# Causal-attention phase: PSUM banks reassigned between output accumulation and row-max tiles, with part of a later iteration's max work moved forward on the tensor engine

A Trainium2 kernel in raw Bass, reviewed for correctness before it was run.

## The reference

~~~python
import numpy as np
import jax
import jax.numpy as jnp
def _softmax(x, axis=-1):
    return jax.nn.softmax(x, axis=axis)
def _gelu(x):
    return jax.nn.gelu(x, approximate=True)
def _silu(x):
    return jax.nn.silu(x)
def _sigmoid(x):
    return jax.nn.sigmoid(x)
def _layernorm(x, axis=-1, eps=1e-05):
    m = jnp.mean(x, axis=axis, keepdims=True)
    v = jnp.var(x, axis=axis, keepdims=True)
    return (x - m) / jnp.sqrt(v + eps)
def _scatter_add(tgt, idx, src, axis=0):
    return tgt.at[idx].add(src)
def _segment_sum(src, seg, n):
    return jax.ops.segment_sum(src, seg, n)
kernel_name = 'mk_seq_preln_d1_jaxref_r4_7a21b0'
def setup_inputs(seed: int=0):
    np.random.seed(seed)
    _w = jnp.asarray
    def _L0_attn_setup():
        import jax, jax.numpy as jnp
        import numpy as np
        N_EMBD = 256
        N_HEAD = 16
        HEAD = N_EMBD // N_HEAD
        key = jax.random.key(seed)
        ks = jax.random.split(key, 6)
        B, S = (4, 512)
        scale = 1.0 / np.sqrt(N_EMBD)
        return {'x': jax.random.normal(ks[0], (B, S, N_EMBD), dtype=jnp.float32), 'Wq': jax.random.normal(ks[1], (N_EMBD, N_EMBD), dtype=jnp.float32) * scale, 'Wk': jax.random.normal(ks[2], (N_EMBD, N_EMBD), dtype=jnp.float32) * scale, 'Wv': jax.random.normal(ks[3], (N_EMBD, N_EMBD), dtype=jnp.float32) * scale, 'Wo': jax.random.normal(ks[4], (N_EMBD, N_EMBD), dtype=jnp.float32) * scale, 'bo': jnp.zeros((N_EMBD,), dtype=jnp.float32)}
    _L0_attn_in = _L0_attn_setup()
    def _L0_ffn_setup():
        import jax, jax.numpy as jnp
        import numpy as np
        INT8_MAX = 127.0
        def _absmax_scale(x, axes):
            amax = jnp.max(jnp.abs(x), axis=axes, keepdims=True)
            return jnp.maximum(amax, 1e-12) / INT8_MAX
        key = jax.random.key(seed)
        k1, k2 = jax.random.split(key)
        lhs = jax.random.normal(k1, (4, 2048, 256), dtype=jnp.float32)
        rhs = jax.random.normal(k2, (256, 256), dtype=jnp.float32)
        return {'lhs': lhs, 'rhs': rhs}
    _L0_ffn_in = _L0_ffn_setup()
    _d = {'L0_attn_x': _L0_attn_in['x'], 'L0_attn_Wq': _L0_attn_in['Wq'], 'L0_attn_Wk': _L0_attn_in['Wk'], 'L0_attn_Wv': _L0_attn_in['Wv'], 'L0_attn_Wo': _L0_attn_in['Wo'], 'L0_attn_bo': _L0_attn_in['bo'], 'L0_ffn_rhs': _L0_ffn_in['rhs']}
    _x0 = _d['L0_attn_x']
    _d['L0_attn_x'] = jax.random.normal(jax.random.fold_in(jax.random.key(seed), 1), (4, 2048, 256), dtype=_x0.dtype)
    del _x0
    return _d
def reference(L0_attn_x, L0_attn_Wq, L0_attn_Wk, L0_attn_Wv, L0_attn_Wo, L0_attn_bo, L0_ffn_rhs):
    def _L0_attn_ref(x, Wq, Wk, Wv, Wo, bo):
        import jax, jax.numpy as jnp
        import numpy as np
        N_EMBD = 256
        N_HEAD = 16
        HEAD = N_EMBD // N_HEAD
        B, S, _ = x.shape
        def split_heads(t):
            return t.reshape(B, S, N_HEAD, HEAD).transpose(0, 2, 1, 3)
        q = split_heads(x @ Wq)
        k = split_heads(x @ Wk)
        v = split_heads(x @ Wv)
        scores = jnp.einsum('bhqd,bhkd->bhqk', q, k) * HEAD ** (-0.5)
        causal = jnp.tril(jnp.ones((S, S), dtype=bool))
        scores = jnp.where(causal, scores, -jnp.inf)
        weights = jax.nn.softmax(scores, axis=-1)
        out = jnp.einsum('bhqk,bhkd->bhqd', weights, v)
        out = out.transpose(0, 2, 1, 3).reshape(B, S, N_EMBD)
        return out @ Wo + bo
    def _L0_ffn_ref(lhs, rhs):
        import jax, jax.numpy as jnp
        import numpy as np
        INT8_MAX = 127.0
        def _absmax_scale(x, axes):
            amax = jnp.max(jnp.abs(x), axis=axes, keepdims=True)
            return jnp.maximum(amax, 1e-12) / INT8_MAX
        lhs_scale = _absmax_scale(lhs, (2,))
        rhs_scale = _absmax_scale(rhs, (0,))
        q_lhs = jnp.clip(jnp.round(lhs / lhs_scale), -INT8_MAX, INT8_MAX).astype(jnp.int8)
        q_rhs = jnp.clip(jnp.round(rhs / rhs_scale), -INT8_MAX, INT8_MAX).astype(jnp.int8)
        acc = jax.lax.dot_general(q_lhs, q_rhs, (((2,), (0,)), ((), ())), preferred_element_type=jnp.int32)
        return acc.astype(jnp.float32) * lhs_scale * rhs_scale
    x = L0_attn_x
    x = x + _L0_attn_ref(_layernorm(x, axis=-1), L0_attn_Wq, L0_attn_Wk, L0_attn_Wv, L0_attn_Wo, L0_attn_bo)
    x = x + _L0_ffn_ref(_layernorm(x, axis=-1), L0_ffn_rhs)
    return x
_drawn_inputs = setup_inputs
def setup_inputs(seed=0):
    import zlib
    import numpy as np
    out = dict(_drawn_inputs(seed))
    spreads = {'L0_attn_bo': (0.0, 0.1)}
    factors = {}
    for name, (base, spread) in spreads.items():
        noise = np.random.default_rng([zlib.crc32(name.encode()), seed]).standard_normal(out[name].shape)
        drawn = base * np.exp(spread * noise) if base else spread * noise
        out[name] = jnp.asarray(drawn.astype(out[name].dtype))
    for name, factor in factors.items():
        out[name] = (out[name] * factor).astype(out[name].dtype)
    return out
~~~

## The kernel before

This version passed the check below.

Parts that the change does not touch are left out, as marked.

~~~python
import concourse.bass as bass
from concourse import mybir
from contextlib import ExitStack
F32 = mybir.dt.float32
BF16 = mybir.dt.bfloat16
ALU = mybir.AluOpType
ACT = mybir.ActivationFunctionType
AX = mybir.AxisListType
B, S, D = 4, 2048, 256
H, DH = 16, 16
P = 128
TOK = B * S
CH = 512
NCH = S // CH
TPC = CH // P
KC = D // P
G = 4
NG = H // G
ITS = B * NG
NT = S // P
PARTS = 3
TERMS = [(0, 0), (0, 1), (1, 0), (1, 1), (0, 2), (2, 0)]
ROWS = DH * len(TERMS)
STACK = ROWS + PARTS
NEG = -3.0e38
EPS = 1e-5
MAGIC = 12582912.0
SCALE = float(DH) ** -0.5
def chunk_pairs():
    return [(a, k) for k in reversed(range(NCH)) for a in reversed(range(k, NCH))]
MAX_ITEMS = [(h, a * TPC + t, k) for a, k in chunk_pairs() for t in range(TPC) for h in range(G)]
STEPS = [(c, kb) for c in reversed(range(NCH)) for kb in range(TPC * (c + 1))]
NMAX = len(MAX_ITEMS) + 2
NSTEP = len(STEPS)
LAG = 2
PRING = 4
def step_cols(c, kb):
    return max(0, kb - TPC * c) * P
def over_batches(eng, body):
    with eng.Fori(0, B - 1) as b:
        body(b, False)
    body(B - 1, True)
def hold(eng, sem, value, passed):
    eng.wait_ge(sem, value)
    eng.sem_inc(passed, 1)
def build(nc, x, Wq, Wk, Wv, Wo, bo, Wf, out):
    x_t = x.rearrange("b s d -> (b s) d")
    out_t = out.rearrange("b s d -> (b s) d")
    def dram(name, shape, dt):
        return nc.dram_tensor(name, shape, dt, kind="Internal").ap()
    qk_d = [dram("q_parts", (PARTS, B * D, S), BF16), dram("k_parts", (PARTS, B * D, S), BF16)]
    v_d = dram("v_ones", (ITS, P, NT, G * 32), F32)
    u_d = dram("unnormalised", (ITS * G, 32, S), F32)
    r_d = dram("inverse_sums", (ITS * G, S), F32)
    with ExitStack() as ctx:
        passed = {e: ctx.enter_context(nc.semaphore(f"passed_{e}")) for e in ("sp", "pool", "dve")}
        PS = ctx.enter_context(nc.psum_tensor("psum", [P, 8, 512], F32))
        identf = ctx.enter_context(nc.sbuf_tensor("identf", [P, P], F32))
        identb = ctx.enter_context(nc.sbuf_tensor("identb", [P, P], BF16))
        mask = ctx.enter_context(nc.sbuf_tensor("mask", [P, CH], F32))
        eps = ctx.enter_context(nc.sbuf_tensor("eps", [P, 1], F32))
        constants(nc, passed, identf, identb, mask, eps)
        project(nc, passed, x_t, Wq, Wk, Wv, qk_d, v_d, PS, identf, eps)
        attend(nc, passed, qk_d, v_d, u_d, r_d, PS, identb, mask)
        finish(nc, passed, x_t, Wo, bo, Wf, u_d, r_d, out_t, PS, identf, identb, eps)
def constants(nc, passed, identf, identb, mask, eps):
    with ExitStack() as ctx:
        set_ = ctx.enter_context(nc.semaphore("c_set"))
        done = ctx.enter_context(nc.semaphore("c_done"))
        block = ctx.enter_context(nc.Block())
        @block.gpsimd
        def _(pool):
            nc.gpsimd.memset(identf[:], 0.0).then_inc(set_, 1)
            nc.gpsimd.memset(identb[:], 0.0).then_inc(set_, 1)
            nc.gpsimd.memset(mask[:], 0.0).then_inc(set_, 1)
            nc.gpsimd.memset(eps[:], EPS).then_inc(done, 1)
            hold(pool, set_, 3, passed["pool"])
            for m in (identf, identb):
                nc.gpsimd.affine_select(out=m[:], in_=m[:], compare_op=ALU.not_equal, fill=1.0, base=0,
                                        pattern=[[-1, P]], channel_multiplier=1).then_inc(done, 1)
            nc.gpsimd.affine_select(out=mask[:, CH - P:], in_=mask[:, CH - P:], compare_op=ALU.is_ge, fill=NEG,
                                    base=0, pattern=[[-1, P]], channel_multiplier=1).then_inc(done, 1)
            hold(pool, done, 4, passed["pool"])
def project(nc, passed, x_t, Wq, Wk, Wv, qk_d, v_d, PS, identf, eps):
    ctx = ExitStack()
    with ctx:
        def sb(name, shape, dt=F32):
            return ctx.enter_context(nc.sbuf_tensor(name, shape, dt))
        def sem(name):
            return ctx.enter_context(nc.semaphore(name))
# ... lines 91 to 97 left out
        rstd = [sb(f"rstd{s}", [P, TPC]) for s in range(2)]
        part = [[sb(f"part{s}{i}", [P, 2, KC, CH], BF16) for i in range(PARTS)] for s in range(2)]
        rest = [sb(f"rest{s}", [P, 2, KC, CH]) for s in range(2)]
        vst = [sb(f"vst{s}", [P, TPC, H, 32]) for s in range(2)]
# ... lines 102 to 119 left out
        STORES = 2 * PARTS + NG
        block = ctx.enter_context(nc.Block())
        def ahead(b, c, k):
            return b + (c + k) // NCH, (c + k) % NCH
        @block.sync
        def _(sp):
# ... lines 126 to 128 left out
            for s in range(2):
                sp.sem_inc(stored[s], 16)
            hold(sp, ones_set, 2, passed["sp"])
            load(0, 0)
# ... lines 133 to 135 left out
            def batch(b, last):
                for c in range(NCH):
                    n, s = b * NCH + c, c % 2
                    if not (last and c + 2 >= NCH):
                        hold(sp, xn_ready, n + 1, passed["sp"])
                        load(*ahead(b, c, 2))
                    hold(sp, lo_ready, n * 2 + 2, passed["sp"])
                    for i in range(2):
                        for p in range(PARTS):
                            sp.dma_start(qk_d[i][p, bass.ds(b * D, D), c * CH:(c + 1) * CH]
                                         .rearrange("(o r) t -> r o t", r=P),
# ... lines 147 to 157 left out
        def _(dve):
# ... lines 159 to 187 left out
            for s in range(2):
                nc.vector.memset(vst[s][:, :, :, DH:32], 1.0).then_inc(ones_set, 1)
            dve.sem_inc(rest_ready, 2)
            layernorm(0, 0)
            def batch(b, last):
                for c in range(NCH):
                    if not (last and c + 1 >= NCH):
                        layernorm(*ahead(b, c, 1))
                    split(b, c)
            over_batches(dve, batch)
        @block.scalar
        def _(act):
# ... lines 200 to 203 left out
            def take_xT(b, c):
                n, s = b * NCH + c, c % 2
                act.wait_ge(v_ready, n)
                act.wait_ge(tposed, n + 3)
                nc.scalar.copy(xnT[s][:], PS[:, 0:2, :]).then_inc(xT_ready, 1)
            act.sem_inc(v_staged, 1)
            root(0, 0)
            act.wait_ge(tposed, 3)
            nc.scalar.copy(xnT[0][:], PS[:, 0:2, :]).then_inc(xT_ready, 1)
            def batch(b, last):
                for c in range(NCH):
                    n, s = b * NCH + c, c % 2
                    more = not (last and c + 1 >= NCH)
                    if more:
                        root(*ahead(b, c, 1))
                    act.wait_ge(stored[s], (b * 2 + c // 2) * (16 * STORES) + 16)
                    for i in range(2):
                        act.wait_ge(qk_ready, n * 2 + i + 1)
                        nc.scalar.copy(part[s][0][:, i], PS[:, 2 + 2 * i:4 + 2 * i, :]).then_inc(hi_ready, 1)
                    if more:
                        take_xT(*ahead(b, c, 1))
                    for i in range(2):
                        act.wait_ge(rest_ready, n * 2 + i + 3)
                        nc.scalar.copy(part[s][1][:, i], rest[s][:, i]).then_inc(mid_ready, 1)
                    act.wait_ge(v_ready, n + 2)
                    nc.scalar.copy(vst[s][:, :, :, 0:DH],
                                   PS[:, 6:8, :].rearrange("p b (t h d) -> p (b t) h d", h=H, d=DH)
                                   ).then_inc(v_staged, 1)
            over_batches(act, batch)
        @block.tensor
        def _(pe):
            def transpose(b, c):
                n, s = b * NCH + c, c % 2
                pe.wait_ge(xn_ready, n + 1)
                for f in range(KC):
                    for t in range(TPC):
                        i = nc.tensor.transpose(PS[:, f, t * P:(t + 1) * P], xn[s][:, t, f * P:(f + 1) * P],
                                                identf[:])
                i.then_inc(tposed, 1)
            pe.sem_inc(tposed, 2)
            pe.sem_inc(v_ready, 1)
            transpose(0, 0)
            pe.wait_ge(w_in, 48)
            def batch(b, last):
                for c in range(NCH):
                    n, s = b * NCH + c, c % 2
                    pe.wait_ge(xT_ready, n + 1)
                    for i in range(2):
                        pe.wait_ge(rest_ready, n * 2 + i + 1)
                        for o in range(KC):
                            for k in range(KC):
                                m = nc.tensor.matmul(PS[:, 2 + 2 * i + o, :], w[i][:, k, o * P:(o + 1) * P],
                                                     xnT[s][:, k, :], start=k == 0, stop=k == KC - 1)
                        m.then_inc(qk_ready, 1)
                    if not (last and c + 1 >= NCH):
                        transpose(*ahead(b, c, 1))
                    pe.wait_ge(v_staged, n + 1)
                    for t in range(TPC):
                        for k in range(KC):
                            m = nc.tensor.matmul(PS[:, 6 + t // 2, (t % 2) * D:(t % 2 + 1) * D],
                                                 xnT[s][:, k, t * P:(t + 1) * P], w[2][:, k, :],
                                                 start=k == 0, stop=k == KC - 1)
                    m.then_inc(v_ready, 1)
            over_batches(pe, batch)
def attend(nc, passed, qk_d, v_d, u_d, r_d, PS, identb, mask):
    ctx = ExitStack()
    SN = G * S // P
    with ctx:
        def sb(name, shape, dt=F32):
            return ctx.enter_context(nc.sbuf_tensor(name, shape, dt))
        def sem(name):
            return ctx.enter_context(nc.semaphore(name))
        Q = [sb(f"Q{p}", [STACK, G, S], BF16) for p in range(2)]
        K = [sb(f"K{p}", [STACK, G, S], BF16) for p in range(2)]
        V = [sb(f"V{p}", [P, NT, G * 32]) for p in range(2)]
        prob = [sb(f"prob{s}", [P, G, CH]) for s in range(PRING)]
        ust = [sb(f"ust{s}", [P, CH]) for s in range(2)]
        junk = [sb(f"junk{s}", [P, CH], BF16) for s in range(3)]
        pmax = sb("pmax", [P, G, NT, NCH])
        negm = sb("negm", [P, 2, 2 * NT])
        negr = sb("negr", [P, 2, 2 * NT])
        mparts = sb("mparts", [P, 2, PARTS, 2 * NT], BF16)
        sums = sb("sums", [P, SN])
        inv = sb("inv", [P, SN])
        mT = sb("mT", [PARTS * 2 * NT, 2, P], BF16)
        chunk_in = [[sem(f"chunk_in{p}{c}") for c in range(NCH)] for p in range(2)]
        init = sem("init")
        mrows_in = sem("mrows_in")
        sums_in = sem("sums_in")
        inv_ready = sem("inv_ready")
        r_stored = sem("r_stored")
        s_ready = sem("s_ready")
        exp_done = sem("exp_done")
        masked = sem("masked")
        p_free = sem("p_free")
        u_ready = sem("u_ready")
        u_staged = sem("u_staged")
        u_stored = [sem(f"u_stored{s}") for s in range(2)]
        mx_ready = sem("mx_ready")
        mx_free = sem("mx_free")
        comb = sem("comb")
        mp_ready = sem("mp_ready")
        mT_ready = sem("mT_ready")
        LOADS = 2 * len(TERMS) + 1
        COMB = 4
        MROWS = 16 * 2 * PARTS
        block = ctx.enter_context(nc.Block())
        RING = 3
        SB, UB, MB = 0, RING, RING + 2
        NS = NSTEP * G
        def score_slot(p, i):
            return ((1 - p) * NS + i) % RING
        def last_user(p, i):
            n = (1 - p) * NS + i
            back = next(b for b in range(1, 2 * RING) if (n - b) % (2 * NS) % RING == score_slot(p, i))
            return i - back
        def iterations(eng, body, pairs=ITS // 2 - 1):
            body(0, 0)
            with eng.Fori(0, pairs) as j:
                body(j, 1)
                body(j + 1, 0)
            for it in range(2 * pairs + 1, ITS):
                body(it // 2, it % 2)
        def exists(j, p, k):
            return not isinstance(j, int) or 0 <= 2 * j + p + k < ITS
        def before(j, p):
            return (j, 0) if p == 1 else (j - 1, 1)
        def after(j, p):
            return (j, 1) if p == 0 else (j + 1, 0)
        @block.sync
        def _(sp):
            def load(j, p, c):
                it = j * 2 + p
                cols = slice(c * CH, (c + 1) * CH)
                for st, i in ((Q[p], 0), (K[p], 1)):
                    for t, term in enumerate(TERMS):
                        sp.dma_start(st[t * DH:(t + 1) * DH, :, cols],
                                     qk_d[i][term[i], bass.ds(it * (G * DH), G * DH), cols]
                                     .rearrange("(h d) t -> d h t", d=DH)).then_inc(chunk_in[p][c], 16)
                sp.dma_start(V[p][:, c * TPC:(c + 1) * TPC, :],
                             v_d[bass.ds(it, 1), :, c * TPC:(c + 1) * TPC, :]
                             .rearrange("o p k d -> (o p) k d")).then_inc(chunk_in[p][c], 16)
            def max_rows(j, p):
                it = j * 2 + p
                hold(sp, mT_ready, it + 1, passed["sp"])
                for a in range(2):
                    for i in range(PARTS):
                        sp.dma_start(Q[p][ROWS + i:ROWS + i + 1, 2 * a:2 * a + 2, :]
                                     .rearrange("p h (q n) -> p (h q) n", n=P),
                                     mT[i * 2 * NT:(i + 1) * 2 * NT, a, :]).then_inc(mrows_in, 16)
            def sums_to(it):
                hold(sp, r_stored, it * 16 + 16, passed["sp"])
                sp.dma_start(sums[:], u_d[bass.ds(it * G, G), DH, :].rearrange("h (a n) -> h a n", n=SN)
                             ).then_inc(sums_in, 16)
            def inverses_from(it):
                hold(sp, inv_ready, it + 1, passed["sp"])
                sp.dma_start(r_d[bass.ds(it * G, G), :].rearrange("h (a n) -> (h a) n", n=SN),
                             inv[:]).then_inc(r_stored, 16)
            sp.sem_inc(r_stored, 16)
            for s in range(2):
                sp.sem_inc(u_stored[s], 16)
            for p in range(2):
                for c in reversed(range(NCH)):
                    load(0, p, c)
            max_rows(0, 0)
            def body(j, p):
                it = j * 2 + p
                for ci, c in enumerate(reversed(range(NCH))):
                    hold(sp, u_staged, it * NCH + ci + 3, passed["sp"])
                    sp.dma_start(u_d[bass.ds(it * G, G), :, c * CH:(c + 1) * CH].rearrange("h r t -> (h r) t"),
                                 ust[ci % 2][:]).then_inc(u_stored[ci % 2], 16)
                    if exists(j, p, 2):
                        load(j + 1, p, c)
                    if ci == 0 and exists(j, p, -1):
                        for s in range(2):
                            hold(sp, u_stored[s], it * 32 + 16, passed["sp"])
                        sums_to(it - 1)
                    if ci == 1:
                        if exists(j, p, -1):
                            inverses_from(it - 1)
                        if exists(j, p, 1):
                            max_rows(*after(j, p))
            iterations(sp, body, ITS // 2 - 2)
            for s in range(2):
                hold(sp, u_stored[s], 16 + ITS * NCH // 2 * 16, passed["sp"])
            sums_to(ITS - 1)
            inverses_from(ITS - 1)
            hold(sp, r_stored, ITS * 16 + 16, passed["sp"])
        @block.tensor
        def _(pe):
            def max_tile(j, p, k):
                it = j * 2 + p
                pe.wait_ge(mx_free, it * NMAX + k + 1)
                bank = PS[:, MB + k % RING, :]
                if k >= len(MAX_ITEMS):
                    a = k - len(MAX_ITEMS)
                    if a == 0:
                        pe.wait_ge(mp_ready, it + 1)
                    nc.tensor.transpose(bank.bitcast(BF16)[0:PARTS * 2 * NT, 0:P],
                                        mparts[:, a].rearrange("p x q -> p (x q)"), identb[:]
                                        ).then_inc(mx_ready, 1)
                    return
                h, qt, kc = MAX_ITEMS[k]
                if k % (G * TPC) == 0:
                    for c in {qt // TPC, kc}:
                        pe.wait_ge(chunk_in[p][c], (j + 1) * (16 * LOADS))
                n = CH if kc < qt // TPC else (qt % TPC + 1) * P
                nc.tensor.matmul(bank[:, 0:n], Q[p][0:ROWS, h, qt * P:(qt + 1) * P],
                                 K[p][0:ROWS, h, kc * CH:kc * CH + n], start=True, stop=True
                                 ).then_inc(mx_ready, 1)
            def values(j, p, k):
                it = j * 2 + p
                c, kb = STEPS[k]
                lo = step_cols(c, kb)
                ci = NCH - 1 - c
                if kb == 0:
                    pe.wait_ge(u_staged, it * NCH + ci + 1)
                pe.wait_ge(exp_done, it * NS + (k + 1) * G + RING)
                if kb >= TPC * c:
                    pe.wait_ge(masked, it * NT + ci * TPC + kb - TPC * c + 1)
                last = kb == TPC * (c + 1) - 1
                for h in range(G):
                    m = nc.tensor.matmul(PS[32 * h:32 * h + 32, UB + ci % 2, lo:CH], V[p][:, kb, 32 * h:32 * h + 32],
                                         prob[k % PRING][:, h, 0:CH - lo], start=kb == 0, stop=last,
                                         skip_group_check=True)
                m.then_inc(p_free, 1)
            spread = 35
            cols = [CH - step_cols(*s) for s in STEPS]
            cost = [70 + (CH if k < q // TPC else (q % TPC + 1) * P) for h, q, k in MAX_ITEMS]
            upto = [sum(sum(cost[:n + 1]) * sum(cols[:spread]) <= sum(cost) * sum(cols[:k + 1])
                        for n in range(len(cost))) for k in range(NSTEP)]
            def body(j, p):
                it = j * 2 + p
                nj, np_ = after(j, p)
                more = exists(j, p, 1)
                pe.wait_ge(mrows_in, it * MROWS + MROWS)
                if not more:
                    for c in range(NCH):
                        pe.wait_ge(chunk_in[p][c], (j + 1) * (16 * LOADS))
                done = 0
                for k, (c, kb) in enumerate(STEPS):
                    todo = list(range(done, upto[k])) if more else []
                    done = upto[k]
                    if more and k == spread + 1:
                        todo += range(len(MAX_ITEMS), NMAX)
                    lo = step_cols(c, kb)
                    for h in range(G):
                        i = k * G + h
                        pe.wait_ge(exp_done, it * NS + last_user(p, i) + 1 + RING)
                        nc.tensor.matmul(PS[:, SB + score_slot(p, i), 0:CH - lo], K[p][:, h, kb * P:(kb + 1) * P],
                                         Q[p][:, h, c * CH + lo:(c + 1) * CH], start=True, stop=True
                                         ).then_inc(s_ready, 1)
                        if todo:
                            max_tile(nj, np_, todo.pop(0))
                        if h == 1:
                            if k >= LAG:
                                values(j, p, k - LAG)
                            elif exists(j, p, -1):
                                values(*before(j, p), NSTEP + k - LAG)
                    for i in todo:
                        max_tile(nj, np_, i)
                if not more:
                    for k in range(NSTEP - LAG, NSTEP):
                        values(j, p, k)
            pe.sem_inc(p_free, PRING)
            pe.wait_ge(init, 3)
            for k in range(NMAX):
                max_tile(0, 0, k)
            iterations(pe, body)
        @block.scalar
        def _(act):
            act.sem_inc(exp_done, RING)
            act.sem_inc(u_staged, 2)
            ends = [k for k, (c, kb) in enumerate(STEPS) if kb == TPC * (c + 1) - 1]
            def take(j, p, ci):
                it = j * 2 + p
                act.wait_ge(p_free, it * NSTEP + PRING + ends[ci] + 1)
                act.wait_ge(u_stored[ci % 2], it * 32 + ci // 2 * 16 + 16)
                nc.scalar.copy(ust[ci % 2][:], PS[:, UB + ci % 2, :]).then_inc(u_staged, 1)
            def body(j, p):
                it = j * 2 + p
                for k, (c, kb) in enumerate(STEPS):
                    n = CH - step_cols(c, kb)
                    act.wait_ge(p_free, it * NSTEP + k + 1)
                    for h in range(G):
                        i = k * G + h
                        act.wait_ge(s_ready, it * NS + i + 1)
                        nc.scalar.activation(prob[k % PRING][:, h, 0:n], PS[:, SB + score_slot(p, i), 0:n],
                                             ACT.Exp, scale=SCALE).then_inc(exp_done, 1)
                    if k - LAG in ends:
                        take(j, p, ends.index(k - LAG))
                    if k == LAG - 1 and exists(j, p, -1):
                        take(*before(j, p), NCH - 1)
                if not exists(j, p, 1):
                    take(j, p, NCH - 1)
            iterations(act, body)
        @block.gpsimd
        def _(pool):
            for p in range(2):
                nc.gpsimd.memset(K[p][ROWS:STACK, :, :], 1.0).then_inc(init, 1)
            def body(j, p):
                it = j * 2 + p
                for k, (c, kb) in enumerate(STEPS):
                    if kb < TPC * c:
                        continue
                    hold(pool, exp_done, it * NS + (k + 1) * G + RING, passed["pool"])
                    d = prob[k % PRING][:, :, 0:P]
                    nc.gpsimd.affine_select(out=d, in_=d, compare_op=ALU.is_ge, fill=0.0, base=0,
                                            pattern=[[0, G], [1, P]], channel_multiplier=-1).then_inc(masked, 1)
            iterations(pool, body)
        @block.vector
        def _(dve):
            def invert(it):
                dve.wait_ge(sums_in, it * 16 + 16)
                dve.wait_ge(r_stored, it * 16 + 16)
                nc.vector.reciprocal(inv[:], sums[:]).then_inc(inv_ready, 1)
            def maxima(j, p, sums_of=None):
                it = j * 2 + p
                n_diag = 0
                for k, (h, qt, kc) in enumerate(MAX_ITEMS):
                    if sums_of is not None and k == len(MAX_ITEMS) * 5 // 8:
                        invert(sums_of)
                    if kc < qt // TPC:
                        dve.wait_ge(mx_ready, it * NMAX + k + 1)
                    else:
                        hold(dve, mx_ready, it * NMAX + k + 1, passed["dve"])
                    bank = PS[:, MB + k % RING, :]
                    o = pmax[:, h, qt, kc:kc + 1]
                    if kc < qt // TPC:
                        nc.vector.tensor_reduce(o, bank, axis=AX.X, op=ALU.max).then_inc(mx_free, 1)
                    else:
                        n = (qt % TPC + 1) * P
                        nc.vector.tensor_tensor_reduce(out=junk[n_diag % 3][:, 0:n], in0=bank[:, 0:n],
                                                       in1=mask[:, CH - n:CH], scale=1.0, scalar=NEG, op0=ALU.add,
                                                       op1=ALU.max, accum_out=o).then_inc(mx_free, 1)
                        n_diag += 1
                dve.wait_ge(mx_free, it * NMAX + len(MAX_ITEMS) + RING)
                neg = negm[:].rearrange("p a q -> p (a q)")
                nc.vector.tensor_reduce(neg, pmax[:].rearrange("p h q c -> p (h q) c"), axis=AX.X, op=ALU.max,
                                        negate=True).then_inc(comb, 1)
                dve.wait_ge(comb, it * COMB + 1)
                nc.vector.tensor_copy(mparts[:, :, 0, :], negm[:]).then_inc(comb, 1)
                dve.wait_ge(comb, it * COMB + 2)
                nc.vector.tensor_tensor(negr[:], negm[:], mparts[:, :, 0, :], ALU.subtract).then_inc(comb, 1)
                dve.wait_ge(comb, it * COMB + 3)
                nc.vector.tensor_copy(mparts[:, :, 1, :], negr[:]).then_inc(comb, 1)
                dve.wait_ge(comb, it * COMB + 4)
                nc.vector.tensor_tensor(mparts[:, :, 2, :], negr[:], mparts[:, :, 1, :],
                                        ALU.subtract).then_inc(mp_ready, 1)
                if exists(j, p, -1):
                    dve.wait_ge(mrows_in, it * MROWS)
                for a in range(2):
                    k = len(MAX_ITEMS) + a
                    dve.wait_ge(mx_ready, it * NMAX + k + 1)
                    i = nc.vector.tensor_copy(mT[:, a, :],
                                              PS[:, MB + k % RING, :].bitcast(BF16)[0:PARTS * 2 * NT, 0:P])
                    i.then_inc(mx_free, 1)
                dve.wait_ge(mx_free, it * NMAX + NMAX + RING)
                dve.sem_inc(mT_ready, 1)
            dve.sem_inc(mx_free, RING)
            nc.vector.memset(pmax[:], NEG).then_inc(init, 1)
            dve.wait_ge(init, 3)
            maxima(0, 0)
            def body(j, p):
                prev = j * 2 + p - 1 if exists(j, p, -1) else None
                if exists(j, p, 1):
                    maxima(*after(j, p), sums_of=prev)
                else:
                    invert(prev)
            iterations(dve, body)
            invert(ITS - 1)
def finish(nc, passed, x_t, Wo, bo, Wf, u_d, r_d, out_t, PS, identf, identb, eps):
    ctx = ExitStack()
    with ctx:
        def sb(name, shape, dt=F32):
            return ctx.enter_context(nc.sbuf_tensor("f_" + name, shape, dt))
        def sem(name):
            return ctx.enter_context(nc.semaphore("f_" + name))
        wo = sb("wo", [P, KC, D])
        wf = sb("wf", [P, KC, D])
        wfT = sb("wfT", [P, KC, D])
        wqT = sb("wqT", [P, KC, D], BF16)
        wq = sb("wq", [P, KC, D], BF16)
        wamax = sb("wamax", [P, KC])
        wscale = sb("wscale", [P, KC])
        winv = sb("winv", [P, KC])
        wsb = sb("wsb", [P, KC, P])
        wsc = sb("wsc", [P, D])
        bo_in = sb("bo_in", [1, D])
        bo_rest = sb("bo_rest", [1, D])
        bo_row = sb("bo_row", [1, PARTS, 2, D], BF16)
        bo3 = sb("bo3", [PARTS, 2 * D], BF16)
        ones3 = sb("ones3", [PARTS, P], BF16)
        xs = [sb(f"x{s}", [P, TPC, D]) for s in range(4)]
        us = [sb(f"us{s}", [P, KC, CH]) for s in range(4)]
        rs = [sb(f"rs{s}", [P, KC, CH]) for s in range(4)]
        oT = [sb(f"oT{s}", [P, KC, CH]) for s in range(2)]
        x1 = [sb(f"x1{s}", [P, TPC, D]) for s in range(4)]
        hn = [sb(f"hn{s}", [P, TPC, D]) for s in range(2)]
        hq = [sb(f"hq{s}", [P, TPC, D]) for s in range(2)]
        hr = [sb(f"hr{s}", [P, TPC, D]) for s in range(2)]
        hi = [sb(f"hi{s}", [P, TPC, D], BF16) for s in range(2)]
        hT = [sb(f"hT{s}", [P, KC, CH], BF16) for s in range(2)]
        tmp = [sb(f"tmp{s}", [P, TPC, D]) for s in range(2)]
        yo = [sb(f"yo{s}", [P, TPC, D]) for s in range(2)]
        stats = [sb(f"stats{s}", [P, TPC, 6]) for s in range(2)]
# ... lines 610 to 639 left out
        LOADS = 1 + 2 * KC
        YB, TB, ZB = 0, 4, 6
# ... lines 642 to 656 left out
        def _(sp):
# ... lines 658 to 675 left out
            for s in range(2):
                sp.sem_inc(out_done[s], 16)
            load(0, 0)
            sp.dma_start(wo[:], Wo.rearrange("(k p) n -> p k n", p=P)).then_inc(w_in, 16)
# ... lines 680 to 689 left out
        def _(pool):
# ... lines 691 to 695 left out
            def residual(b, c):
# ... lines 697 to 699 left out
                nc.gpsimd.tensor_tensor(yo[s][:], tmp[s][:], x1[c % 4][:], ALU.add).then_inc(yo_ready, 1)
            pool.sem_inc(oT_ready, 2)
            pool.sem_inc(yo_ready, 4)
            def step(b, c):
                ahead(b, c, 4, divide)
                ahead(b, c, 0, residual)
            steps(pool, step)
        @block.tensor
        def _(pe):
            def out_proj_half(b, c, second=False):
                n, s = b * NCH + c, c % 2
                if not second:
                    pe.wait_ge(x1_ready, n + 3)
                bank = PS[:, YB + 2 * s + second, :]
                nc.tensor.matmul(bank, ones3[:], bo3[:], start=True, stop=False,
                                 skip_group_check=True)
                if not second:
                    pe.wait_ge(oT_ready, n + 3)
                for t in range(2):
                    for k in range(KC):
                        m = nc.tensor.matmul(bank[:, t * D:(t + 1) * D],
                                             oT[s][:, k, (2 * second + t) * P:(2 * second + t + 1) * P], wo[:, k, :],
                                             start=False, stop=k == KC - 1, skip_group_check=True)
                if second:
                    m.then_inc(y_ready, 1)
            def transpose(b, c):
# ... lines 726 to 728 left out
                for f in range(KC):
                    for t in range(TPC):
                        i = nc.tensor.transpose(
                            PS[:, TB, :].bitcast(BF16)[:, (f * TPC + t) * P:(f * TPC + t + 1) * P],
                            hi[s][:, t, f * P:(f + 1) * P], identb[:])
                i.then_inc(hT_ps, 1)
            def ffn(b, c):
# ... lines 736 to 738 left out
                for t in range(TPC):
                    for k in range(KC):
                        m = nc.tensor.matmul(PS[:, ZB + t // 2, (t % 2) * D:(t % 2 + 1) * D],
                                             hT[s][:, k, t * P:(t + 1) * P], wq[:, k, :],
                                             start=k == 0, stop=k == KC - 1)
                m.then_inc(z_ready, 1)
            pe.sem_inc(y_ready, 2)
            pe.wait_ge(w_in, 48)
            for o in range(KC):
                for k in range(KC):
                    i = nc.tensor.transpose(PS[:, TB + 1, o * D + k * P:o * D + (k + 1) * P],
                                            wf[:, k, o * P:(o + 1) * P], identf[:])
            i.then_inc(wpe, 1)
            pe.wait_ge(wt, 7)
            for k in range(KC):
                for o in range(KC):
                    i = nc.tensor.transpose(PS[:, ZB, :].bitcast(BF16)[:, k * D + o * P:k * D + (o + 1) * P],
                                            wqT[:, o, k * P:(k + 1) * P], identb[:])
            i.then_inc(wpe, 1)
            for o in range(KC):
                i = nc.tensor.matmul(PS[:, ZB + 1, o * P:(o + 1) * P], wsb[:, o, :], identf[:],
                                     start=True, stop=True)
            i.then_inc(wpe, 1)
# ... lines 762 to 770 left out
        def _(act):
# ... lines 772 to 789 left out
            def take_hT(b, c):
                n, s = b * NCH + c, c % 2
                act.wait_ge(hT_ps, n + 1)
                nc.scalar.copy(hT[s][:].rearrange("p k t -> p (k t)"),
                               PS[:, TB, :].bitcast(BF16)).then_inc(hT_ready, 1)
            act.sem_inc(hT_ready, 1)
            def step(b, c):
                ahead(b, c, 0, take_hT)
# ... lines 798 to 802 left out
        def _(dve):
            dve.sem_inc(x1_ready, 4)
            dve.sem_inc(tmp_ready, 1)
            nc.vector.memset(ones3[:], 1.0).then_inc(bo_parts, 1)
            dve.wait_ge(w_in, 48)
# ... lines 808 to 898 left out
_INS = ['L0_attn_x', 'L0_attn_Wq', 'L0_attn_Wk', 'L0_attn_Wv', 'L0_attn_Wo', 'L0_attn_bo', 'L0_ffn_rhs']
def kernel(**inputs):
# ... lines 901 to 906 left out
    for name in _INS:
        a = _np.ascontiguousarray(inputs[name])
        arrays[f"in_{name}"] = a
        args.append(nc.dram_tensor(f"in_{name}", a.shape, _mybir.dt.from_np(a.dtype), kind="ExternalInput").ap())
    out = nc.dram_tensor("out_0", (B, S, D), F32, kind="ExternalOutput").ap()
    build(nc, *args, out)
    r = _run(nc, [arrays], core_ids=[0])
    return r.results[0]["out_0"]
~~~

## The change

The attention phase gives one PSUM bank less to the unnormalised output and one more to the row-max score tiles, so the vector engine sees a four-deep ring (`MRING`). The tensor engine also starts the first `EARLY` max tiles of the iteration after next during the last steps of the current one, where it previously had no max work. The remaining tiles are spread over the first `SPREAD` steps as before. This should keep the vector engine fed across iteration boundaries.

~~~diff
--- before.py
+++ after.py
@@ -33,8 +33,10 @@
 NMAX = len(MAX_ITEMS) + 2
 NSTEP = len(STEPS)
 LAG = 2
 PRING = 4
+SPREAD = 35
+EARLY = 24
 def step_cols(c, kb):
     return max(0, kb - TPC * c) * P
 def over_batches(eng, body):
     with eng.Fori(0, B - 1) as b:
@@ -307,17 +309,21 @@
         LOADS = 2 * len(TERMS) + 1
         COMB = 4
         MROWS = 16 * 2 * PARTS
         block = ctx.enter_context(nc.Block())
-        RING = 3
-        SB, UB, MB = 0, RING, RING + 2
+        RING, UBANKS = 3, 1
+        MRING = 8 - RING - UBANKS
+        SB, UB, MB = 0, RING, RING + UBANKS
         NS = NSTEP * G
         def score_slot(p, i):
             return ((1 - p) * NS + i) % RING
         def last_user(p, i):
             n = (1 - p) * NS + i
             back = next(b for b in range(1, 2 * RING) if (n - b) % (2 * NS) % RING == score_slot(p, i))
             return i - back
+        def max_slot(p, k):
+            assert 2 * NMAX % MRING == 0
+            return MB + (p * NMAX + k) % MRING
         def iterations(eng, body, pairs=ITS // 2 - 1):
             body(0, 0)
             with eng.Fori(0, pairs) as j:
                 body(j, 1)
@@ -393,9 +399,9 @@
         def _(pe):
             def max_tile(j, p, k):
                 it = j * 2 + p
                 pe.wait_ge(mx_free, it * NMAX + k + 1)
-                bank = PS[:, MB + k % RING, :]
+                bank = PS[:, max_slot(p, k), :]
                 if k >= len(MAX_ITEMS):
                     a = k - len(MAX_ITEMS)
                     if a == 0:
                         pe.wait_ge(mp_ready, it + 1)
@@ -416,60 +422,67 @@
                 c, kb = STEPS[k]
                 lo = step_cols(c, kb)
                 ci = NCH - 1 - c
                 if kb == 0:
-                    pe.wait_ge(u_staged, it * NCH + ci + 1)
+                    pe.wait_ge(u_staged, it * NCH + ci + 3 - UBANKS)
                 pe.wait_ge(exp_done, it * NS + (k + 1) * G + RING)
                 if kb >= TPC * c:
                     pe.wait_ge(masked, it * NT + ci * TPC + kb - TPC * c + 1)
                 last = kb == TPC * (c + 1) - 1
                 for h in range(G):
-                    m = nc.tensor.matmul(PS[32 * h:32 * h + 32, UB + ci % 2, lo:CH], V[p][:, kb, 32 * h:32 * h + 32],
+                    m = nc.tensor.matmul(PS[32 * h:32 * h + 32, UB + ci % UBANKS, lo:CH], V[p][:, kb, 32 * h:32 * h + 32],
                                          prob[k % PRING][:, h, 0:CH - lo], start=kb == 0, stop=last,
                                          skip_group_check=True)
                 m.then_inc(p_free, 1)
-            spread = 35
             cols = [CH - step_cols(*s) for s in STEPS]
             cost = [70 + (CH if k < q // TPC else (q % TPC + 1) * P) for h, q, k in MAX_ITEMS]
-            upto = [sum(sum(cost[:n + 1]) * sum(cols[:spread]) <= sum(cost) * sum(cols[:k + 1])
-                        for n in range(len(cost))) for k in range(NSTEP)]
+            upto = [EARLY + sum(sum(cost[EARLY:n + 1]) * sum(cols[:SPREAD]) <= sum(cost[EARLY:]) * sum(cols[:k + 1])
+                                for n in range(EARLY, len(cost))) for k in range(NSTEP)]
             def body(j, p):
                 it = j * 2 + p
                 nj, np_ = after(j, p)
                 more = exists(j, p, 1)
+                early = list(range(EARLY)) if exists(j, p, 2) else []
                 pe.wait_ge(mrows_in, it * MROWS + MROWS)
                 if not more:
                     for c in range(NCH):
                         pe.wait_ge(chunk_in[p][c], (j + 1) * (16 * LOADS))
-                done = 0
+                done = EARLY
                 for k, (c, kb) in enumerate(STEPS):
                     todo = list(range(done, upto[k])) if more else []
                     done = upto[k]
-                    if more and k == spread + 1:
+                    if more and k == SPREAD + 1:
                         todo += range(len(MAX_ITEMS), NMAX)
+                    todo = [(nj, np_, i) for i in todo]
+                    if k > SPREAD + 1:
+                        n = -(-len(early) // (NSTEP - k))
+                        todo += [(j + 1, p, i) for i in early[:n]]
+                        early = early[n:]
                     lo = step_cols(c, kb)
                     for h in range(G):
                         i = k * G + h
                         pe.wait_ge(exp_done, it * NS + last_user(p, i) + 1 + RING)
                         nc.tensor.matmul(PS[:, SB + score_slot(p, i), 0:CH - lo], K[p][:, h, kb * P:(kb + 1) * P],
                                          Q[p][:, h, c * CH + lo:(c + 1) * CH], start=True, stop=True
                                          ).then_inc(s_ready, 1)
                         if todo:
-                            max_tile(nj, np_, todo.pop(0))
+                            max_tile(*todo.pop(0))
                         if h == 1:
                             if k >= LAG:
                                 values(j, p, k - LAG)
                             elif exists(j, p, -1):
                                 values(*before(j, p), NSTEP + k - LAG)
                     for i in todo:
-                        max_tile(nj, np_, i)
+                        max_tile(*i)
                 if not more:
                     for k in range(NSTEP - LAG, NSTEP):
                         values(j, p, k)
             pe.sem_inc(p_free, PRING)
             pe.wait_ge(init, 3)
             for k in range(NMAX):
                 max_tile(0, 0, k)
+            for k in range(EARLY):
+                max_tile(0, 1, k)
             iterations(pe, body)
         @block.scalar
         def _(act):
             act.sem_inc(exp_done, RING)
@@ -478,9 +491,9 @@
             def take(j, p, ci):
                 it = j * 2 + p
                 act.wait_ge(p_free, it * NSTEP + PRING + ends[ci] + 1)
                 act.wait_ge(u_stored[ci % 2], it * 32 + ci // 2 * 16 + 16)
-                nc.scalar.copy(ust[ci % 2][:], PS[:, UB + ci % 2, :]).then_inc(u_staged, 1)
+                nc.scalar.copy(ust[ci % 2][:], PS[:, UB + ci % UBANKS, :]).then_inc(u_staged, 1)
             def body(j, p):
                 it = j * 2 + p
                 for k, (c, kb) in enumerate(STEPS):
                     n = CH - step_cols(c, kb)
@@ -526,9 +539,9 @@
                     if kc < qt // TPC:
                         dve.wait_ge(mx_ready, it * NMAX + k + 1)
                     else:
                         hold(dve, mx_ready, it * NMAX + k + 1, passed["dve"])
-                    bank = PS[:, MB + k % RING, :]
+                    bank = PS[:, max_slot(p, k), :]
                     o = pmax[:, h, qt, kc:kc + 1]
                     if kc < qt // TPC:
                         nc.vector.tensor_reduce(o, bank, axis=AX.X, op=ALU.max).then_inc(mx_free, 1)
                     else:
@@ -536,9 +549,9 @@
                         nc.vector.tensor_tensor_reduce(out=junk[n_diag % 3][:, 0:n], in0=bank[:, 0:n],
                                                        in1=mask[:, CH - n:CH], scale=1.0, scalar=NEG, op0=ALU.add,
                                                        op1=ALU.max, accum_out=o).then_inc(mx_free, 1)
                         n_diag += 1
-                dve.wait_ge(mx_free, it * NMAX + len(MAX_ITEMS) + RING)
+                dve.wait_ge(mx_free, it * NMAX + len(MAX_ITEMS) + MRING)
                 neg = negm[:].rearrange("p a q -> p (a q)")
                 nc.vector.tensor_reduce(neg, pmax[:].rearrange("p h q c -> p (h q) c"), axis=AX.X, op=ALU.max,
                                         negate=True).then_inc(comb, 1)
                 dve.wait_ge(comb, it * COMB + 1)
@@ -555,13 +568,13 @@
                 for a in range(2):
                     k = len(MAX_ITEMS) + a
                     dve.wait_ge(mx_ready, it * NMAX + k + 1)
                     i = nc.vector.tensor_copy(mT[:, a, :],
-                                              PS[:, MB + k % RING, :].bitcast(BF16)[0:PARTS * 2 * NT, 0:P])
+                                              PS[:, max_slot(p, k), :].bitcast(BF16)[0:PARTS * 2 * NT, 0:P])
                     i.then_inc(mx_free, 1)
-                dve.wait_ge(mx_free, it * NMAX + NMAX + RING)
+                dve.wait_ge(mx_free, it * NMAX + NMAX + MRING)
                 dve.sem_inc(mT_ready, 1)
-            dve.sem_inc(mx_free, RING)
+            dve.sem_inc(mx_free, MRING)
             nc.vector.memset(pmax[:], NEG).then_inc(init, 1)
             dve.wait_ge(init, 3)
             maxima(0, 0)
             def body(j, p):
~~~

## The check

The check is the build for the chip, then a run in the instruction-level simulator with its race detector on. The run must end, and the outputs must be finite and agree with the reference within bounds. The ways it can end:

A. it passes
B. a data race: two accesses to the same memory (SBUF, PSUM or DRAM) that nothing orders, a PSUM bank conflict among them
C. a semaphore race: a wait that different increments can meet, or an increment or clear that is not ordered with a wait and can change what the wait sees
D. deadlock or hang: instructions wait on each other for ever, whether the build finds the cycle, the simulator stops, or the run times out
E. NaN or inf turns up in an output or on the way
F. wrong values: finite, but they differ from the reference by more than the check allows
G. a read of memory that was never written or still holds another tile's data, or an access out of bounds
H. the build refuses the kernel: no space, an operand or instruction that the hardware rules do not allow, or a check of the builder such as low-precision accumulation
I. the chip stops the program with an error

## The review, before the run

**Bank map.** Scores use banks 0–2, output uses bank 3, and max tiles use banks 4–7. `max_slot` is `4 + (162p + k) % 4`. Since 2·162 = 324 is a multiple of 4, the ring continues across iterations and the assert holds. Safe.

**mx_free.** DVE seeds 4, and tile g waits for g+1, so tile g−4 has been consumed before its bank is rewritten. PE order is global: tiles 24..159 of it+1, then 160 and 161, then 0..23 of it+2. DVE consumes in the same order. Both self-waits now use `MRING`. Safe.

**Single output bank.** `values` at kb == 0 waits `it * NCH + ci + 2`. With the seed of 2, every earlier chunk has been copied out. ACT runs `take` at step end+2, and PE needs it at step end+3, so there is no cycle. `ust` keeps two buffers guarded by `u_stored`. Safe.

**Early operands.** Tiles 0..23 need chunks 3 and 2 of it+2. SP loads those after the `ci` 0 and 1 stagings of the current iteration. PE waits on `chunk_in` at k = 0 and k = 16. The early tiles read only `0:ROWS`, so `max_rows` does not collide. Safe while it+2 exists.

**junk (least trusted).** Diagonal tiles write `junk[n_diag % 3][:, 0:n]`, and there are still three junk buffers. The order between two writes of one buffer came from the old ring. With RING = 3, PE tile k waited until DVE had finished tile k−3, and `hold(dve, mx_ready, ...)` carried that back to DVE.

The ring is now four deep, so `mx_ready` for tile k proves only that tile k−4 is finished. The first 16 items, pair (3, 3), are all diagonal. In `maxima(0, 0)`, tile 3 writes `junk[0]`, as tile 0 did, both over 128 columns. PE tile 3 needs `mx_free >= 4`, which the seed alone supplies, so no semaphore shows that tile 0 has completed.

Both writes are on VectorE, so hardware order probably makes the bytes harmless. The rest of the visible DVE code nevertheless waits on its own completions (`comb`, `init`, `mx_free`). Three rotating scratch buffers exactly matched to a ring of three suggest that such overlaps must be ordered by semaphore. If the race detector does not credit same-engine program order for write after write, it reports this at the start of attention.

**End of the loop.** `early = list(range(EARLY)) if exists(j, p, 2) else []` relies on `exists`, which returns True for any symbolic j. PE runs `iterations(pe, body)` with pairs = 7, so the loop covers iterations 1..14. Iteration 14 is `body(j + 1, 0)` with a symbolic index, so it emits early tiles for iteration 16, which does not exist.

The first such tile waits `chunk_in[0][3] >= 9 * 208 = 1872`. SP issues eight loads into that parity, so the semaphore ends at 1664. SP avoids this trap by passing `ITS // 2 - 2`. Even without that wait, tile 4 needs `mx_free >= 2597`, against a final value of 2596. PE therefore stops at iteration 14 for ever, and the version cannot pass. The remaining question is whether the junk overlap is reported first.

**Other items.**
- `mparts`, `mT`, `negm` and `pmax` keep their old chains through `mp_ready`, `mx_ready`, `mrows_in` and `comb`. Safe.
- `done` starts at 24 and `upto` reaches 160 by step 34. The transposes follow at step 36, and the early tiles run 8 per step in steps 37–39. Every tile is issued once.
- Shapes, dtypes, matmul flags and numerics are unchanged. Each head's output stays in its own 32-partition quadrant, so `start` on one head does not clear another.
- PSUM bank conflicts: ACT reads bank 3 only between `p_free` and `u_staged`, and DVE reads banks 4–7 only under `mx_ready`/`mx_free`. Safe.

The unordered scratch write comes in the first few tiles, and the impossible wait comes fourteen iterations later.

Chances: A 2%, B 52%, C 2%, D 41%, E 0.5%, F 1%, G 0.5%, H 1%, I 0%.

Forecast: B

## The result

The version failed with a data race.

~~~text
RaceCondition: Single-core race (core 0)
WRITE(junk0) without proper synchronization with prior op WRITE(junk0) which is DVE instruction #276, but this WRITE is only synchronized with DVE instructions through #275.
Prior Instruction I-9608 : DVE TENSOR_TENSOR_REDUCE_ADD_MAX out=[dt.bfloat16@junk0_set:[[512, 128], [1, 128]], dt.float32@pmax_set+51:[[256, 128], [1, 1]]] in=[dt.float32@psum_set+2048:[[4096, 128], [1, 128]], dt.float32@mask_set+384:[[512, 128], [1, 128]], -300000000000000000000000000000000000000, 1] isa_opcode=174 verify=True op_name=TENSOR_TENSOR_REDUCE_ADD_MAX rd1_en=True subdim=0 shape=CustomDveShape.TTSS imm2=0.0 row=1 perf_max=0 stateful=False 
Current Instruction I-9617 : DVE TENSOR_TENSOR_REDUCE_ADD_MAX out=[dt.bfloat16@junk0_set:[[512, 128], [1, 128]], dt.float32@pmax_set+243:[[256, 128], [1, 1]]] in=[dt.float32@psum_set+3584:[[4096, 128], [1, 128]], dt.float32@mask_set+384:[[512, 128], [1, 128]], -300000000000000000000000000000000000000, 1] isa_opcode=174 verify=True op_name=TENSOR_TENSOR_REDUCE_ADD_MAX rd1_en=True subdim=0 shape=CustomDveShape.TTSS imm2=0.0 row=1 perf_max=0 stateful=False 
~~~

## The repair

A later version passed the same check. Against the failing version:

~~~diff
--- before.py
+++ after.py
@@ -274,19 +274,19 @@
         def sb(name, shape, dt=F32):
             return ctx.enter_context(nc.sbuf_tensor(name, shape, dt))
         def sem(name):
             return ctx.enter_context(nc.semaphore(name))
         Q = [sb(f"Q{p}", [STACK, G, S], BF16) for p in range(2)]
         K = [sb(f"K{p}", [STACK, G, S], BF16) for p in range(2)]
         V = [sb(f"V{p}", [P, NT, G * 32]) for p in range(2)]
         prob = [sb(f"prob{s}", [P, G, CH]) for s in range(PRING)]
         ust = [sb(f"ust{s}", [P, CH]) for s in range(2)]
-        junk = [sb(f"junk{s}", [P, CH], BF16) for s in range(3)]
+        junk = [sb(f"junk{s}", [P, CH], BF16) for s in range(NCH)]
         pmax = sb("pmax", [P, G, NT, NCH])
         negm = sb("negm", [P, 2, 2 * NT])
         negr = sb("negr", [P, 2, 2 * NT])
         mparts = sb("mparts", [P, 2, PARTS, 2 * NT], BF16)
         sums = sb("sums", [P, SN])
         inv = sb("inv", [P, SN])
         mT = sb("mT", [PARTS * 2 * NT, 2, P], BF16)
         chunk_in = [[sem(f"chunk_in{p}{c}") for c in range(NCH)] for p in range(2)]
         init = sem("init")
@@ -476,19 +476,19 @@
                 if not more:
                     for k in range(NSTEP - LAG, NSTEP):
                         values(j, p, k)
             pe.sem_inc(p_free, PRING)
             pe.wait_ge(init, 3)
             for k in range(NMAX):
                 max_tile(0, 0, k)
             for k in range(EARLY):
                 max_tile(0, 1, k)
-            iterations(pe, body)
+            iterations(pe, body, ITS // 2 - 2)
         @block.scalar
         def _(act):
             act.sem_inc(exp_done, RING)
             act.sem_inc(u_staged, 2)
             ends = [k for k, (c, kb) in enumerate(STEPS) if kb == TPC * (c + 1) - 1]
             def take(j, p, ci):
                 it = j * 2 + p
                 act.wait_ge(p_free, it * NSTEP + PRING + ends[ci] + 1)
                 act.wait_ge(u_stored[ci % 2], it * 32 + ci // 2 * 16 + 16)
@@ -540,19 +540,19 @@
                         dve.wait_ge(mx_ready, it * NMAX + k + 1)
                     else:
                         hold(dve, mx_ready, it * NMAX + k + 1, passed["dve"])
                     bank = PS[:, max_slot(p, k), :]
                     o = pmax[:, h, qt, kc:kc + 1]
                     if kc < qt // TPC:
                         nc.vector.tensor_reduce(o, bank, axis=AX.X, op=ALU.max).then_inc(mx_free, 1)
                     else:
                         n = (qt % TPC + 1) * P
-                        nc.vector.tensor_tensor_reduce(out=junk[n_diag % 3][:, 0:n], in0=bank[:, 0:n],
+                        nc.vector.tensor_tensor_reduce(out=junk[n_diag % len(junk)][:, 0:n], in0=bank[:, 0:n],
                                                        in1=mask[:, CH - n:CH], scale=1.0, scalar=NEG, op0=ALU.add,
                                                        op1=ALU.max, accum_out=o).then_inc(mx_free, 1)
                         n_diag += 1
                 dve.wait_ge(mx_free, it * NMAX + len(MAX_ITEMS) + MRING)
                 neg = negm[:].rearrange("p a q -> p (a q)")
                 nc.vector.tensor_reduce(neg, pmax[:].rearrange("p h q c -> p (h q) c"), axis=AX.X, op=ALU.max,
                                         negate=True).then_inc(comb, 1)
                 dve.wait_ge(comb, it * COMB + 1)
                 nc.vector.tensor_copy(mparts[:, :, 0, :], negm[:]).then_inc(comb, 1)
~~~

## Which parts matter

Each of these was run through the same check:

- only the part of the repair at lines 283 to 283 (from `junk = [sb(f"junk{s}", [P, CH], BF16) for s in range(3)]`) of the failing version: failed with a data race, as before
- only the part of the repair at lines 485 to 485 (from `iterations(pe, body)`) of the failing version: failed with a data race, as before
- only the part of the repair at lines 549 to 549 (from `nc.vector.tensor_tensor_reduce(out=junk[n_diag % 3][:, 0:n], in0=bank[`) of the failing version: failed with a data race, as before
- the repair without its part at lines 283 to 283 (from `junk = [sb(f"junk{s}", [P, CH], BF16) for s in range(3)]`) of the failing version: failed with a data race, as before
- the repair without its part at lines 485 to 485 (from `iterations(pe, body)`) of the failing version: deadlocked ("DeadlockException: Deadlock detected! / simulate(): machine quiescent with 8 timeline(s) still parked — deadlock: /   core 0 I-11925: parked on SemWait { wait: SyncWait { sync_type: semaphore, id: 135, ant_name: Some("sums_in"), wait_mode: sem_ge_imm, wait_value: Some(240), wait_reg: None }, receive_overhead_ns: 11 }")
- the repair without its part at lines 549 to 549 (from `nc.vector.tensor_tensor_reduce(out=junk[n_diag % 3][:, 0:n], in0=bank[`) of the failing version: failed with a data race, as before

## Why

The race is over the scratch buffers of the diagonal max tiles. `junk` has three buffers and is indexed `junk[n_diag % 3]`. The change set `MRING = 8 - RING - UBANKS`, which is 8 − 3 − 1 = 4, and left those two lines alone.

Within one `maxima` call, the only order between one diagonal write and a later one in the same buffer went through the tensor engine. PE tile k waits `pe.wait_ge(mx_free, it * NMAX + k + 1)`. The vector engine then waits on `mx_ready` for tile k.

With the earlier seed of 3, tile 3 needed `mx_free >= 4`, so tile 0's reduction had to finish first. `hold(dve, mx_ready, ...)` carried that fact back to the vector engine. After `dve.sem_inc(mx_free, MRING)` the seed alone is 4, so `mx_ready` for tile 3 proves nothing about tile 0.

The message names exactly these two tiles. `pmax` holds 4·16·4 values per partition, at offset h·64 + qt·4 + kc.
- Offset 51 is h = 0, qt = 12, kc = 3, which is item 0.
- Offset 243 is h = 3 with the same qt and kc, which is item 3.
- PSUM offsets 2048 and 3584 are banks 4 and 7, which `max_slot` gives for k = 0 and k = 3 when p = 0. `maxima(0, 0)` is the first such call in the code.

Both tiles write 128 columns of `junk0`. The tool says the later write is ordered only through #275, while tile 0 is #276.

Two lines of the repair remove the race, and they work only together: `range(NCH)` (four buffers) and `n_diag % len(junk)`. Four buffers under `% 3` leave the fourth unused. `% len(junk)` over three buffers is still `% 3`. The runs agree: either line alone, or the repair lacking either one, fails with a data race as before. With both, diagonal tiles that share a buffer are at least four items apart, which is the distance the ring of four orders.

This cures the overlap by separating the bytes; no wait is added. The count is written `NCH`, which equals `MRING` here but is not tied to it.

The third line, `iterations(pe, body, ITS // 2 - 2)`, has nothing to do with the race. Alone it leaves the race; without it the repair deadlocks. It cures a second fault of the same change, which the race hid:
- With the default of 7 pairs, the last loop trip runs iteration 14 as `body(j + 1, 0)`. A symbolic j makes `exists(j, p, 2)` true, so early tiles for iteration 16 are emitted.
- At step 37 the first of them waits `chunk_in[0][3]` ≥ 9·208 = 1872. SP loads that parity eight times, 1664 in all, so nothing ever meets the wait.
- The printed waiter, `sums_in` at 240, is `invert(14)`, which the vector engine reaches in its body for iteration 15. SP's `sums_to(14)` stands in its own body for iteration 15, behind `u_staged` ≥ 63. That value needs the first output chunk of iteration 15, which PE never starts.
- With 6 pairs, iterations 13 to 15 are unrolled and `exists` sees real integers.

The other seven parked waits are not printed, so PE's place comes from the code. Only one report is printed, so how often the scratch race recurs in later iterations is not shown.

## On a chip

The scratch race would probably do no harm on a chip: `junk` is only ever written inside `attend`, never read, so the order of the two writes cannot reach an output. That rests on the code; nothing shown was run on hardware. The second fault, the wait for 1872, would hang a chip too, since no instruction raises that semaphore so far.

## The review in hindsight

The forecast was right, and the deciding step was carrying the new ring depth to a buffer that the change did not touch: "`mx_ready` for tile k proves only that tile k−4 is finished". The review named tiles 0 and 3 and `junk[0]`, with the seed of 4 as the reason, and the tool reported that pair.

It also found the second fault. It counted 1872 against 1664 and pointed to SP's `ITS // 2 - 2`; the run of the repair without its `iterations` line deadlocked. The letter then turned on which fault comes first, and the review placed the scratch write in the first tiles and the impossible wait at iteration 14.

One argument was weaker than it needed to be. "Both writes are on VectorE, so hardware order probably makes the bytes harmless" leans on engine order. The stronger ground in the code is that nothing reads `junk`. The review also left open whether the detector credits program order on one engine; the message shows that it does not for these two writes.

## What to carry to other kernels

When a ring gets deeper, look for every buffer whose reuse was ordered only by that ring's back-pressure, scratch outputs on the consumer engine included, and compare its count and its modulus with the new depth. The race detector here did not accept program order on one engine as order between two writes of the same bytes. When work is issued further ahead, check that the last trips see real indices, because a guard that returns true for a symbolic loop index can emit work for an iteration that does not exist. A first reported failure can hide a second one, so count the waits at the end of the loop as well.
